# Start-up rework of the two-layer gated convolution: tensor-engine warm-up, weight preparation split by slot offset, earlier first group-0 visits, reordered first loads

A Trainium2 kernel in raw Bass, reviewed for correctness before it was run.

## The reference

~~~python
import numpy as np
import jax
import jax.numpy as jnp
def _softmax(x, axis=-1):
    return jax.nn.softmax(x, axis=axis)
def _gelu(x):
    return jax.nn.gelu(x, approximate=True)
def _silu(x):
    return jax.nn.silu(x)
def _sigmoid(x):
    return jax.nn.sigmoid(x)
def _layernorm(x, axis=-1, eps=1e-05):
    m = jnp.mean(x, axis=axis, keepdims=True)
    v = jnp.var(x, axis=axis, keepdims=True)
    return (x - m) / jnp.sqrt(v + eps)
def _scatter_add(tgt, idx, src, axis=0):
    return tgt.at[idx].add(src)
def _segment_sum(src, seg, n):
    return jax.ops.segment_sum(src, seg, n)
kernel_name = 'mk_conv_seq_d1_conv_nchw256_r4_849ad8'
def setup_inputs(seed: int=0):
    np.random.seed(seed)
    _w = jnp.asarray
    def _rec_inputs():
        import jax
        import jax.numpy as jnp
        _gk = jax.random.key(seed)
        x = -0.0003957 + 1 * jax.random.normal(jax.random.fold_in(_gk, 1), (16, 64, 56, 56), jnp.float32)
        return x
    x = _rec_inputs()
    def _L0_conv_setup():
        import jax, jax.numpy as jnp
        import numpy as np
        EPS = 1e-05
        CG_GROUPS = 4
        CG_ALPHA = 2.0
        def conv3x3(x, w, stride=1):
            return jax.lax.conv_general_dilated(x, w, window_strides=(stride, stride), padding=((1, 1), (1, 1)), dimension_numbers=('NCHW', 'OIHW', 'NCHW'))
        def qconv_cg(x, w, theta):
            cin = x.shape[1]
            base = cin // CG_GROUPS
            yp = conv3x3(x[:, :base], w[:, :base])
            yr = conv3x3(x[:, base:], w[:, base:])
            d = jax.nn.sigmoid(CG_ALPHA * (yp - theta[None, :, None, None]))
            return yp + d * yr
        def bn(x, gamma, beta, mean, var):
            inv = gamma * jax.lax.rsqrt(var + EPS)
            return x * inv[None, :, None, None] + (beta - mean * inv)[None, :, None, None]
        key = jax.random.key(seed)
        k0, k1, k2 = jax.random.split(key, 3)
        C = 64
        x = jax.random.normal(k0, (16, C, 56, 56), jnp.float32)
        scale = 1.0 / np.sqrt(C * 9)
        w_a = jax.random.normal(k1, (C, C, 3, 3), jnp.float32) * scale
        w_b = jax.random.normal(k2, (C, C, 3, 3), jnp.float32) * scale
        z = jnp.zeros((C,), jnp.float32)
        o = jnp.ones((C,), jnp.float32)
        return dict(x=x, w_a=w_a, theta_a=z, gamma_a=o, beta_a=z, mean_a=z, var_a=o, w_b=w_b, theta_b=z, gamma_b=o, beta_b=z, mean_b=z, var_b=o)
    _L0_conv_all = _L0_conv_setup()
    _L0_conv_in = {k: v for k, v in _L0_conv_all.items() if k in ('w_a', 'theta_a', 'gamma_a', 'beta_a', 'mean_a', 'var_a', 'w_b', 'theta_b', 'gamma_b', 'beta_b', 'mean_b', 'var_b')}
    del _L0_conv_all
    return {'x': x, 'L0_conv_w_a': _L0_conv_in['w_a'], 'L0_conv_theta_a': _L0_conv_in['theta_a'], 'L0_conv_gamma_a': _L0_conv_in['gamma_a'], 'L0_conv_beta_a': _L0_conv_in['beta_a'], 'L0_conv_mean_a': _L0_conv_in['mean_a'], 'L0_conv_var_a': _L0_conv_in['var_a'], 'L0_conv_w_b': _L0_conv_in['w_b'], 'L0_conv_theta_b': _L0_conv_in['theta_b'], 'L0_conv_gamma_b': _L0_conv_in['gamma_b'], 'L0_conv_beta_b': _L0_conv_in['beta_b'], 'L0_conv_mean_b': _L0_conv_in['mean_b'], 'L0_conv_var_b': _L0_conv_in['var_b']}
def reference(x, L0_conv_w_a, L0_conv_theta_a, L0_conv_gamma_a, L0_conv_beta_a, L0_conv_mean_a, L0_conv_var_a, L0_conv_w_b, L0_conv_theta_b, L0_conv_gamma_b, L0_conv_beta_b, L0_conv_mean_b, L0_conv_var_b):
    import jax
    import jax.numpy as jnp
    def _L0_conv_ref(x, w_a, theta_a, gamma_a, beta_a, mean_a, var_a, w_b, theta_b, gamma_b, beta_b, mean_b, var_b):
        import jax, jax.numpy as jnp
        import numpy as np
        EPS = 1e-05
        CG_GROUPS = 4
        CG_ALPHA = 2.0
        def conv3x3(x, w, stride=1):
            return jax.lax.conv_general_dilated(x, w, window_strides=(stride, stride), padding=((1, 1), (1, 1)), dimension_numbers=('NCHW', 'OIHW', 'NCHW'))
        def qconv_cg(x, w, theta):
            cin = x.shape[1]
            base = cin // CG_GROUPS
            yp = conv3x3(x[:, :base], w[:, :base])
            yr = conv3x3(x[:, base:], w[:, base:])
            d = jax.nn.sigmoid(CG_ALPHA * (yp - theta[None, :, None, None]))
            return yp + d * yr
        def bn(x, gamma, beta, mean, var):
            inv = gamma * jax.lax.rsqrt(var + EPS)
            return x * inv[None, :, None, None] + (beta - mean * inv)[None, :, None, None]
        h = jax.nn.relu(bn(qconv_cg(x, w_a, theta_a), gamma_a, beta_a, mean_a, var_a))
        h = bn(qconv_cg(h, w_b, theta_b), gamma_b, beta_b, mean_b, var_b)
        return jax.nn.relu(x + h)
    def _gn(v, G=32, eps=1e-05):
        B_, C_, H_, W_ = v.shape
        g = v.reshape(B_, G, C_ // G, H_, W_)
        m = jnp.mean(g, axis=(2, 3, 4), keepdims=True)
        s = jnp.var(g, axis=(2, 3, 4), keepdims=True)
        return ((g - m) / jnp.sqrt(s + eps)).reshape(v.shape)
    def _ln_c(v, eps=1e-06):
        m = jnp.mean(v, axis=1, keepdims=True)
        s = jnp.var(v, axis=1, keepdims=True)
        return (v - m) / jnp.sqrt(s + eps)
    def _ln_t(v, eps=1e-05):
        m = jnp.mean(v, axis=-1, keepdims=True)
        s = jnp.var(v, axis=-1, keepdims=True)
        return (v - m) / jnp.sqrt(s + eps)
    def _to_tokens(v):
        B_, C_, H_, W_ = v.shape
        return v.reshape(B_, C_, H_ * W_).transpose(0, 2, 1)
    def _from_tokens(t, like):
        B_, C_, H_, W_ = like.shape
        return t.transpose(0, 2, 1).reshape(B_, C_, H_, W_)
    x = _L0_conv_ref(x, L0_conv_w_a, L0_conv_theta_a, L0_conv_gamma_a, L0_conv_beta_a, L0_conv_mean_a, L0_conv_var_a, L0_conv_w_b, L0_conv_theta_b, L0_conv_gamma_b, L0_conv_beta_b, L0_conv_mean_b, L0_conv_var_b)
    return x
_drawn_inputs = setup_inputs
def setup_inputs(seed=0):
    import zlib
    import numpy as np
    out = dict(_drawn_inputs(seed))
    spreads = {'L0_conv_theta_a': (0.0, 0.428),
     'L0_conv_gamma_a': (1.0, 0.2),
     'L0_conv_beta_a': (0.0, 0.1),
     'L0_conv_mean_a': (0.0, 0.1),
     'L0_conv_var_a': (1.0, 0.2),
     'L0_conv_theta_b': (0.0, 0.352),
     'L0_conv_gamma_b': (1.0, 0.2),
     'L0_conv_beta_b': (0.0, 0.1),
     'L0_conv_mean_b': (0.0, 0.1),
     'L0_conv_var_b': (1.0, 0.2)}
    factors = {}
    for name, (base, spread) in spreads.items():
        noise = np.random.default_rng([zlib.crc32(name.encode()), seed]).standard_normal(out[name].shape)
        drawn = base * np.exp(spread * noise) if base else spread * noise
        out[name] = jnp.asarray(drawn.astype(out[name].dtype))
    for name, factor in factors.items():
        out[name] = (out[name] * factor).astype(out[name].dtype)
    return out
~~~

## The kernel before

This version passed the check below.

~~~python
from contextlib import ExitStack
import concourse.bass as bass
from concourse import mybir
ALU = mybir.AluOpType
ACT = mybir.ActivationFunctionType
F32 = mybir.dt.float32
F32R = mybir.dt.float32r
P = 128
EPS = 1e-5
ALPHA = 2.0
GROUPS = 4
TAPS = 3
BANK = 512
GR = 16
ROWS = 2 * GR
BLK, BLK_B = 8, 9
YR_BANKS, YP_BANKS = 5, 3
ROUND = 4
TURNS = ((0, 1, 2, 3), (0, 3, 2, 1), (1, 0, 3, 2), (2, 1, 0, 3))
OFFSET = (20, 0, 6, 12)
FIRST_GROUP = (1, 2, 3, 1)
LAST_GROUP = (3, 1, 2, 3)
XH_IMGS, X_IMGS, H_IMGS, OUT_IMGS, MIX = 4, 6, 4, 2, 4
MARGIN = 8
AHEAD, SOON = 6, 4
def gated_conv_pair_kernel(nc, x, w_a, theta_a, gamma_a, beta_a, mean_a, var_a,
                           w_b, theta_b, gamma_b, beta_b, mean_b, var_b, out):
    B, C, H, W = x.shape
    assert C == GROUPS * GR and GROUPS * ROWS == P and B % 2 == 0
    SLOTS = H // 2
    XS = SLOTS + 1
    PITCH = W + 1
    HALF = BLK // 2
    HRING = H_IMGS * XS
    assert BLK_B * PITCH - 1 <= BANK and SLOTS == 3 * BLK + HALF and B % H_IMGS == 0
    A_PAIR = 7
    NA = B // 2 * A_PAIR
    b_blocks = [(ring * HRING + t, min(BLK_B, HRING - t))
                for ring in range(B // H_IMGS) for t in range(0, HRING, BLK_B)]
    NB = len(b_blocks)
    assert all(k >= BLK for t, k in b_blocks)
    def a_slots(n):
        pair, r = divmod(n, A_PAIR)
        if r == A_PAIR - 1:
            return [(2 * pair, 3 * BLK, HALF), (2 * pair + 1, 3 * BLK, HALF)]
        return [(2 * pair + r // 3, r % 3 * BLK, BLK)]
    def a_of(img, slot):
        return img // 2 * A_PAIR + (A_PAIR - 1 if slot >= 3 * BLK else img % 2 * 3 + slot // BLK)
    def a_needed(m):
        t, k = b_blocks[m]
        places = [divmod(t, XS) for t in range(t, t + k + 1) if t < B * XS]
        return max(a_of(img, s - 1) for img, s in places if s) + 1
    def b_pieces(m):
        t, n = b_blocks[m]
        col, cut = 0, []
        while n:
            k = min(n, X_IMGS * XS - t % (X_IMGS * XS), OUT_IMGS * XS - t % (OUT_IMGS * XS))
            cut.append((col, t, k))
            col, t, n = col + k * W, t + k, n - k
        return cut
    def b_done(img, slot=XS):
        return sum(t < XS * img + slot for t, k in b_blocks)
    order, place = [], {}
    for n in range(NA + NB):
        na = sum(kind == "a" for kind, m in order)
        nb = len(order) - na
        ready = nb < NB and na >= a_needed(nb) and place["a", a_needed(nb) - 1] + MARGIN <= n
        blk = ("b", nb) if na == NA or ready and order[-1][0] == "a" else ("a", na)
        place[blk] = n
        order.append(blk)
    TOTAL = len(order)
    assert TOTAL % ROUND == 0
    def visits(g, b):
        return b // ROUND * ROUND + TURNS[g].index(b % ROUND) + 1
    def group_before(g, b):
        if g in (0, FIRST_GROUP[b % ROUND]):
            return None
        return g - 1 if g > 1 else GROUPS - 1
    def slots_of(blk):
        kind, n = blk
        return b_blocks[n][1] if kind == "b" else BLK
    def leading(blk):
        return 0 if slots_of(blk) == BLK_B else 1
    CHUNKS = ((0, BLK + 1), (BLK + 1, 2 * BLK + 1), (2 * BLK + 1, XS))
    def chunk_of(n):
        pair, r = divmod(n, A_PAIR)
        return None if r == A_PAIR - 1 else (2 * pair + r // 3, r % 3)
    def chunks_needed(n):
        pair, r = divmod(n, A_PAIR)
        return 6 * pair + min(r + 1, 6)
    with ExitStack() as ctx:
        def sb(name, shape, dt=F32):
            return ctx.enter_context(nc.sbuf_tensor(name, shape, dt))
        def sem(name):
            return ctx.enter_context(nc.semaphore(name))
        x32 = sb("x32", [P, X_IMGS * XS, W])
        x_hi = sb("x_hi", [P, XH_IMGS, 1 + XS * PITCH + 1], F32R)
        x_lo = sb("x_lo", [P, XH_IMGS, 1 + XS * PITCH + 1], F32R)
        h_hi = sb("h_hi", [P, 1 + (HRING + 1) * PITCH + 1], F32R)
        h_lo = sb("h_lo", [P, 1 + (HRING + 1) * PITCH + 1], F32R)
        mix = sb("mix", [P, MIX, BLK_B * W])
        rows_out = sb("rows_out", [P, OUT_IMGS * XS, W])
        w_nat = [sb(f"w_nat{k}", [C, C, TAPS, TAPS]) for k in range(2)]
        w_pad = [sb(f"w_pad{k}", [C, TAPS + 1, TAPS, C, 2]) for k in range(2)]
        w_hi = [sb(f"w_hi{k}", [P, 2 * TAPS, P], F32R) for k in range(2)]
        w_lo = [sb(f"w_lo{k}", [P, 2 * TAPS, P], F32R) for k in range(2)]
        ident = sb("ident", [C, C])
        prm_rows = sb("prm_rows", [10, C])
        prm_dup = sb("prm_dup", [10, C, 2])
        prm = sb("prm", [P, 2, 5])
        veps = sb("veps", [P, 2])
        rvar = sb("rvar", [P, 2])
        rstd0 = sb("rstd0", [P, 2])
        sq = sb("sq", [P, 2])
        corr = sb("corr", [P, 2])
        rstd = sb("rstd", [P, 2])
        inv = sb("inv", [P, 2])
        mi = sb("mi", [P, 2])
        shift = sb("shift", [P, 2])
        gate_bias = sb("gate_bias", [P, 2])
        psum_flat = ctx.enter_context(nc.psum_tensor("acc", [P, 8 * BANK], F32))
        psum = psum_flat[:].rearrange("p (b n) -> p b n", n=BANK)
        w_landed = [sem(f"w_landed{c}") for c in "ab"]
        prm_landed = sem("prm_landed")
        ident_ready = sem("ident_ready")
        wpad_ready = sem("wpad_ready")
        wpad_odd_ready = sem("wpad_odd_ready")
        wt_ready = sem("wt_ready")
        whi_ready = sem("whi_ready")
        wlo_ready = sem("wlo_ready")
        prmdup_ready = sem("prmdup_ready")
        prmT_ready = sem("prmT_ready")
        rvar_ready = sem("rvar_ready")
        rstd0_ready = sem("rstd0_ready")
        prm_chain = sem("prm_chain")
        consts_ready = sem("consts_ready")
        xpads_zero = sem("xpads_zero")
        xcols_zero = sem("xcols_zero")
        hpads_zero = sem("hpads_zero")
        x_first = sem("x_first")
        x_landed = [sem(f"x_landed{n}") for n in range(X_IMGS)]
        xhi_ready = sem("xhi_ready")
        xlo_ready = sem("xlo_ready")
        visit_done = [sem(f"visit_done{g}") for g in range(GROUPS)]
        gate_ready = sem("gate_ready")
        gated_ready = sem("gated_ready")
        mixed_ready = sem("mixed_ready")
        h_ready = sem("h_ready")
        hhi_ready = sem("hhi_ready")
        hlo_ready = sem("hlo_ready")
        resid_ready = sem("resid_ready")
        out_ready = sem("out_ready")
        out_stored = [sem(f"out_stored{n}") for n in range(OUT_IMGS)]
        def slots(tile, t, k):
            return tile[:, 1 + t * PITCH:1 + (t + k) * PITCH].rearrange("p (s w) -> p s w", w=PITCH)
        def rows_of(bank, blk):
            first, k = bank * BANK, slots_of(blk)
            if leading(blk):
                at = psum_flat[:, first:first + k * PITCH]
            elif bank:
                at = psum_flat[:, first - 1:first - 1 + k * PITCH]
            else:
                return psum_flat[:, 0:k * PITCH].rearrange("p (s w) -> p s w", w=PITCH)[:, :, :W]
            return at.rearrange("p (s w) -> p s w", w=PITCH)[:, :, 1:]
        def yr_rows(b):
            return rows_of(b % YR_BANKS, order[b])
        def yp_rows(b):
            return rows_of(YR_BANKS + b % YP_BANKS, order[b])
        def mixed(b):
            return mix[:, b % MIX, 0:slots_of(order[b]) * W]
        def mix_rows(b):
            return mixed(b).rearrange("p (s w) -> p s w", w=W)
        def in_middle(tile, n):
            parts = a_slots(n)
            img, s, k = parts[0]
            t = (img % H_IMGS) * XS + 1 + s
            if len(parts) == 1:
                return slots(tile, t, k)[:, :, 1:1 + W]
            pair = slots(tile, (img % H_IMGS) * XS, 2 * XS).rearrange("p (i s) w -> p i s w", i=2)
            return pair[:, :, 1 + s:1 + s + k, 1:1 + W]
        def as_block(tile, n):
            if len(a_slots(n)) == 1:
                return tile.rearrange("p (s w) -> p s w", w=W)
            return tile.rearrange("p (i s w) -> p i s w", i=2, w=W)
        def x_chunk(img, c):
            s0, s1 = CHUNKS[c]
            t = (img % X_IMGS) * XS
            return x32[:, t + s0:t + s1, :]
        def split_chunk(tile, img, c):
            s0, s1 = CHUNKS[c]
            return slots(tile[:, img % XH_IMGS], s0, s1 - s0)[:, :, 1:1 + W]
        block = ctx.enter_context(nc.Block())
        x_rows = x.rearrange("b c (s q) w -> b q c s w", q=2)
        out_rows = out.rearrange("b c (s q) w -> b q c s w", q=2)
        def rows_at(tile, slot0, dram, img, q, s0, s1):
            if q == 0:
                lo, hi, back = max(s0, 1), s1, 1
            else:
                lo, hi, back = s0, min(s1, SLOTS), 0
            return tile[q:P:2, slot0 + lo:slot0 + hi, :], dram[img, 1 - q, :, lo - back:hi - back, :]
        def load_x(eng, img, s0, s1, done, parities=(0, 1)):
            for q in parities:
                to, src = rows_at(x32, (img % X_IMGS) * XS, x_rows, img, q, s0, s1)
                eng.dma_start(to, src).then_inc(done, 16)
        @block.sync
        def _(sp):
            def store(img, s0=0, s1=XS):
                sp.wait_ge(out_ready, b_done(img, s1))
                for q in range(2):
                    got, to = rows_at(rows_out, (img % OUT_IMGS) * XS, out_rows, img, q, s0, s1)
                    sp.dma_start(to, got).then_inc(out_stored[img % OUT_IMGS], 16)
            sp.dma_start(w_nat[0][:].rearrange("o i a b -> o (i a b)"),
                         w_a.rearrange("o i a b -> o (i a b)")).then_inc(w_landed[0], 16)
            sp.wait_ge(xpads_zero, 1)
            load_x(sp, 0, 0, BLK + 1, x_first, (0,))
            sp.dma_start(w_nat[1][:].rearrange("o i a b -> o (i a b)"),
                         w_b.rearrange("o i a b -> o (i a b)")).then_inc(w_landed[1], 16)
            load_x(sp, 0, BLK + 1, XS, x_landed[0])
            sp.wait_ge(xpads_zero, 2)
            for img in range(1, X_IMGS):
                load_x(sp, img, 0, XS, x_landed[img])
            for img in range(B):
                if img + X_IMGS < B:
                    sp.wait_ge(resid_ready, b_done(img))
                    load_x(sp, img + X_IMGS, 0, XS, x_landed[img % X_IMGS])
                if img < B - 1:
                    store(img)
            ends = [t + k - XS * (B - 1) for t, k in b_blocks[-4:]]
            for s0, s1 in zip([0] + ends, ends):
                store(B - 1, s0, s1)
            sp.wait_ge(out_stored[0], 32 * (B // OUT_IMGS))
            sp.wait_ge(out_stored[1], 32 * (B // OUT_IMGS + len(ends) - 1))
        @block.gpsimd
        def _(pool):
            nc.gpsimd.memset(ident[:], 0.0).then_inc(ident_ready, 1)
            pool.wait_ge(ident_ready, 1)
            nc.gpsimd.affine_select(out=ident[:], in_=ident[:], compare_op=ALU.not_equal, fill=1.0,
                                    base=0, pattern=[[-1, C]], channel_multiplier=1
                                    ).then_inc(ident_ready, 1)
            rows = [theta_a, gamma_a, beta_a, mean_a, var_a, theta_b, gamma_b, beta_b, mean_b, var_b]
            for n, v in enumerate(rows):
                pool.dma_start(prm_rows[n:n + 1, :], v.rearrange("(a c) -> a c", a=1)
                               ).then_inc(prm_landed, 16)
            for n, t in enumerate((h_hi, h_lo)):
                nc.gpsimd.memset(t[:, 0:1].bitcast(F32), 0.0)
                nc.gpsimd.memset(t[:, 1::PITCH].bitcast(F32), 0.0).then_inc(hpads_zero, 1)
                pool.wait_ge(hpads_zero, 2 * n + 1)
                nc.gpsimd.memset(slots(t, 0, HRING + 1)[:, 0:HRING + 1:XS, :].bitcast(F32), 0.0
                                 ).then_inc(hpads_zero, 1)
        @block.tensor
        def _(pe):
            def weights(k, bank):
                pe.wait_ge(wpad_ready, 3 * k + 3)
                pe.wait_ge(wpad_odd_ready, k + 1)
                for c in range(2):
                    for dx in range(TAPS):
                        tap = c * TAPS + dx
                        to = psum[:, bank + tap // 4, tap % 4 * P:(tap % 4 + 1) * P]
                        to = to.rearrange("p (c q) -> p q c", q=2)
                        for mq in range(2):
                            last = pe.transpose(
                                to[:, mq], w_pad[k][:, 2 * c - mq + 1, dx].rearrange("o i q -> o (i q)"),
                                ident[:])
                last.then_inc(wt_ready, 1)
            pe.wait_ge(ident_ready, 2)
            weights(0, 6)
            def moving(blk, part, c, dx, g):
                kind, n = blk
                rows = slice(g * ROWS, (g + 1) * ROWS)
                back = 1 - leading(blk)
                if kind == "a":
                    tile = (x_hi, x_lo)[part]
                    parts = a_slots(n)
                    img, s, k = parts[0]
                    at = back + (s + c) * PITCH + dx
                    if len(parts) == 1:
                        return tile[rows, img % XH_IMGS, at:at + k * PITCH]
                    return tile[rows, img % XH_IMGS:img % XH_IMGS + 2, at:at + k * PITCH]
                t, k = b_blocks[n]
                at = back + (t % HRING + c) * PITCH + dx
                return (h_hi, h_lo)[part][rows, at:at + k * PITCH - back]
            def sums(bank, blk):
                kind, n = blk
                to = psum[:, bank, 0:slots_of(blk) * PITCH - 1 + leading(blk)]
                if kind == "a" and len(a_slots(n)) == 2:
                    return to.rearrange("p (i w) -> p i w", i=2)
                return to
            UNITS = 2 * TAPS * 3
            def unit(g, b, u):
                kind, n = blk = order[b]
                k = 0 if kind == "a" else 1
                kind3, tap = divmod(u, 2 * TAPS)
                part, w = ((0, w_hi[k]), (0, w_lo[k]), (1, w_hi[k]))[kind3]
                c, dx = divmod(tap, TAPS)
                bank = YR_BANKS + b % YP_BANKS if g == 0 else b % YR_BANKS
                alone = g == 0
                return pe.matmul(sums(bank, blk), w[g * ROWS:(g + 1) * ROWS, tap],
                                 moving(blk, part, c, dx, g),
                                 start=(u == 0 and (alone or g == FIRST_GROUP[b % ROUND])),
                                 stop=(u == UNITS - 1 and (alone or g == LAST_GROUP[b % ROUND])))
            for step in range(UNITS * TOTAL + max(OFFSET)):
                if step == 13:
                    pe.wait_ge(wlo_ready, 2)
                    weights(1, 6)
                if step == 16:
                    pe.wait_ge(prmdup_ready, 2)
                    pe.transpose(psum[:, 5, 0:10], prm_dup[:].rearrange("n c q -> n (c q)"),
                                 ident[0:10, 0:10]).then_inc(prmT_ready, 1)
                for g in (1, 2, 3, 0):
                    if not 0 <= step - OFFSET[g] < UNITS * TOTAL:
                        continue
                    visit, u = divmod(step - OFFSET[g], UNITS)
                    b = visit // ROUND * ROUND + TURNS[g][visit % ROUND]
                    kind, n = order[b]
                    if u == 0 and g == FIRST_GROUP[b % ROUND]:
                        if kind == "a":
                            pe.wait_ge(xhi_ready, chunks_needed(n))
                            if n == 0:
                                pe.wait_ge(whi_ready, 1)
                        else:
                            pe.wait_ge(hhi_ready, a_needed(n))
                            if n == 0:
                                pe.wait_ge(hpads_zero, 4)
                        if b >= YR_BANKS:
                            pe.wait_ge(gated_ready, b - YR_BANKS + 1)
                    if b == 0 and g == 1 and u == 4:
                        pe.wait_ge(whi_ready, 2)
                    if b == 0 and g == 1 and u == 2 * TAPS:
                        pe.wait_ge(wlo_ready, 2)
                    if u == 4 * TAPS and g == FIRST_GROUP[b % ROUND]:
                        if kind == "a":
                            pe.wait_ge(xlo_ready, chunks_needed(n))
                        else:
                            pe.wait_ge(hlo_ready, a_needed(n))
                    if u == 0 and group_before(g, b):
                        pe.wait_ge(visit_done[group_before(g, b)], visits(group_before(g, b), b))
                    if g == 0 and u == 0 and b >= YP_BANKS:
                        pe.wait_ge(mixed_ready, b - YP_BANKS + 1)
                    if g == 0 and u == 0 and b == 0:
                        pe.wait_ge(rvar_ready, 1)
                    if g == 0 and u == 0 and b == 1:
                        pe.wait_ge(whi_ready, 4)
                        pe.wait_ge(wlo_ready, 4)
                    mm = unit(g, b, u)
                    if u == UNITS - 1:
                        mm.then_inc(visit_done[g], 1)
        @block.scalar
        def _(act):
            def weights_hi(k, bank):
                act.wait_ge(wt_ready, k + 1)
                for lo, hi in ((0, 4), (4, 6)):
                    nc.scalar.activation(w_hi[k][:, lo:hi].rearrange("p t m -> p (t m)"),
                                         psum[:, bank + lo // 4, 0:(hi - lo) * P], ACT.Copy
                                         ).then_inc(whi_ready, 1)
            def weights_odd(k):
                act.wait_ge(w_landed[k], 16)
                nc.scalar.activation(w_pad[k][:, 0:3, :, :, 1], w_nat[k][:].rearrange("o i a b -> o a b i"),
                                     ACT.Copy).then_inc(wpad_odd_ready, 1)
            def split_hi(img, c):
                if img == 0 and c == 0:
                    act.wait_ge(x_first, 32)
                elif c == (1 if img == 0 else 0):
                    act.wait_ge(x_landed[img % X_IMGS], 32 * (img // X_IMGS + 1))
                nc.scalar.activation(split_chunk(x_hi, img, c), x_chunk(img, c), ACT.Copy
                                     ).then_inc(xhi_ready, 1)
            act.wait_ge(xpads_zero, 1)
            load_x(nc.scalar, 0, 0, BLK + 1, x_first, (1,))
            weights_odd(0)
            act.wait_ge(xcols_zero, 1)
            split_hi(0, 0)
            weights_hi(0, 6)
            weights_odd(1)
            for n in range(1, SOON):
                split_hi(*chunk_of(n))
            weights_hi(1, 6)
            act.wait_ge(rvar_ready, 2)
            nc.scalar.activation(rstd0[:], rvar[:], ACT.Sqrt).then_inc(rstd0_ready, 1)
            for n in range(SOON, AHEAD):
                split_hi(*chunk_of(n))
            act.wait_ge(consts_ready, 1)
            def gate(b):
                kind, n = order[b]
                k = 0 if kind == "a" else 1
                act.wait_ge(visit_done[0], visits(0, b))
                if b >= MIX:
                    was, m = order[b - MIX]
                    if was == "a":
                        act.wait_ge(hlo_ready, m + 1)
                    else:
                        act.wait_ge(resid_ready, m + 1)
                nc.scalar.activation(mix_rows(b), yp_rows(b), ACT.Sigmoid, scale=ALPHA,
                                     bias=gate_bias[:, k:k + 1]).then_inc(gate_ready, 1)
            def finish(b):
                kind, n = order[b]
                if kind == "a":
                    act.wait_ge(mixed_ready, b + 1)
                    nc.scalar.activation(mixed(b), mixed(b), ACT.Relu, scale=inv[:, 0:1],
                                         bias=shift[:, 0:1]).then_inc(h_ready, 1)
                    if n == 0:
                        act.wait_ge(hpads_zero, 4)
                    act.wait_ge(h_ready, n + 1)
                    nc.scalar.activation(in_middle(h_hi, n), as_block(mixed(b), n), ACT.Copy
                                         ).then_inc(hhi_ready, 1)
                    return
                act.wait_ge(resid_ready, n + 1)
                for col, t, s in b_pieces(n):
                    at = t % (OUT_IMGS * XS)
                    rows = rows_out[:, at:at + s, :]
                    last = nc.scalar.activation(rows, rows, ACT.Relu, bias=shift[:, 1:2])
                last.then_inc(out_ready, 1)
            def split_ahead(b):
                kind, n = order[b]
                if kind == "a" and n + AHEAD < NA and chunk_of(n + AHEAD):
                    split_hi(*chunk_of(n + AHEAD))
            for b in range(0, TOTAL, ROUND):
                gate(b)
                split_ahead(b)
                gate(b + 1)
                split_ahead(b + 1)
                finish(b)
                gate(b + 2)
                finish(b + 1)
                finish(b + 2)
                split_ahead(b + 2)
                gate(b + 3)
                finish(b + 3)
                split_ahead(b + 3)
        @block.vector
        def _(dve):
            def zero_x_pads(lo, hi):
                pads = x32[:, lo * XS:hi * XS].rearrange("p (i s) w -> p i s w", s=XS)
                nc.vector.memset(pads[:, :, 0:XS:XS - 1, :], 0.0).then_inc(xpads_zero, 1)
            zero_x_pads(0, 1)
            zero_x_pads(1, X_IMGS)
            for t in (x_hi, x_lo):
                nc.vector.memset(t[:, :, 0].bitcast(F32), 0.0)
                last = nc.vector.memset(t[:, :, 1::PITCH].bitcast(F32), 0.0)
            last.then_inc(xcols_zero, 1)
            def weights_even(k):
                for q in range(2):
                    nc.vector.memset(w_pad[k][:, TAPS * q, :, :, q], 0.0).then_inc(wpad_ready, 1)
                dve.wait_ge(w_landed[k], 16)
                nc.vector.tensor_copy(w_pad[k][:, 1:4, :, :, 0], w_nat[k][:].rearrange("o i a b -> o a b i")
                                      ).then_inc(wpad_ready, 1)
            weights_even(0)
            def weights_lo(k, bank):
                dve.wait_ge(whi_ready, 2 * k + 2)
                for lo, hi in ((0, 4), (4, 6)):
                    part = w_hi[k][:, lo:hi].rearrange("p t m -> p (t m)")
                    nc.vector.tensor_tensor(w_lo[k][:, lo:hi].rearrange("p t m -> p (t m)"),
                                            psum[:, bank + lo // 4, 0:(hi - lo) * P], part.bitcast(F32),
                                            ALU.subtract).then_inc(wlo_ready, 1)
            chain = [0]
            def link(ins):
                chain[0] += 1
                ins.then_inc(prm_chain, 1)
                dve.wait_ge(prm_chain, chain[0])
            def batch_norms():
                dve.wait_ge(prmT_ready, 1)
                nc.vector.tensor_copy(prm[:].rearrange("p k n -> p (k n)"), psum[:, 5, 0:10]
                                      ).then_inc(rvar_ready, 1)
                dve.wait_ge(rvar_ready, 1)
                theta, gamma, beta, mean, var = (prm[:, :, n] for n in range(5))
                link(nc.vector.tensor_scalar(veps[:], var, EPS, None, ALU.add))
                nc.vector.reciprocal(rvar[:], veps[:]).then_inc(rvar_ready, 1)
                dve.wait_ge(rstd0_ready, 1)
                link(nc.vector.tensor_tensor(sq[:], rstd0[:], rstd0[:], ALU.mult))
                link(nc.vector.tensor_tensor(corr[:], sq[:], veps[:], ALU.mult))
                link(nc.vector.tensor_scalar(corr[:], corr[:], -0.5, 1.5, ALU.mult, ALU.add))
                link(nc.vector.tensor_tensor(rstd[:], rstd0[:], corr[:], ALU.mult))
                link(nc.vector.tensor_tensor(inv[:], gamma, rstd[:], ALU.mult))
                link(nc.vector.tensor_tensor(mi[:], mean, inv[:], ALU.mult))
                link(nc.vector.tensor_tensor(shift[:], beta, mi[:], ALU.subtract))
                nc.vector.tensor_scalar(gate_bias[:], theta, -ALPHA, None, ALU.mult
                                        ).then_inc(consts_ready, 1)
            split = [0]
            def split_lo(img, c):
                split[0] += 1
                dve.wait_ge(xhi_ready, split[0])
                nc.vector.tensor_tensor(split_chunk(x_lo, img, c), x_chunk(img, c),
                                        split_chunk(x_hi, img, c).bitcast(F32), ALU.subtract
                                        ).then_inc(xlo_ready, 1)
            weights_even(1)
            weights_lo(0, 6)
            split_lo(0, 0)
            dve.wait_ge(prm_landed, 160)
            for q in range(2):
                nc.vector.tensor_copy(prm_dup[:, :, q], prm_rows[:]).then_inc(prmdup_ready, 1)
            for n in range(1, SOON):
                split_lo(*chunk_of(n))
            weights_lo(1, 6)
            batch_norms()
            for n in range(SOON, AHEAD):
                split_lo(*chunk_of(n))
            def mix_sums(b):
                dve.wait_ge(gate_ready, b + 1)
                last = LAST_GROUP[b % ROUND]
                dve.wait_ge(visit_done[last], visits(last, b))
                nc.vector.tensor_tensor(mix_rows(b), mix_rows(b), yr_rows(b), ALU.mult).then_inc(gated_ready, 1)
                dve.wait_ge(gated_ready, b + 1)
                nc.vector.tensor_tensor(mix_rows(b), mix_rows(b), yp_rows(b), ALU.add).then_inc(mixed_ready, 1)
                if order[b][0] == "b":
                    residual(b)
            def residual(b):
                n, m = order[b][1], mixed(b)
                dve.wait_ge(mixed_ready, b + 1)
                for col, t, s in b_pieces(n):
                    img = t // XS
                    if img >= OUT_IMGS:
                        dve.wait_ge(out_stored[img % OUT_IMGS], 32 * (img // OUT_IMGS))
                    if (t + s - 1) // XS >= OUT_IMGS and (t + s - 1) // XS != img:
                        nxt = (t + s - 1) // XS
                        dve.wait_ge(out_stored[nxt % OUT_IMGS], 32 * (nxt // OUT_IMGS))
                    at, xt = t % (OUT_IMGS * XS), t % (X_IMGS * XS)
                    last = nc.vector.scalar_tensor_tensor(
                        rows_out[:, at:at + s, :].rearrange("p s w -> p (s w)"),
                        m[:, col:col + s * W], inv[:, 1:2],
                        x32[:, xt:xt + s, :].rearrange("p s w -> p (s w)"), ALU.mult, ALU.add)
                last.then_inc(resid_ready, 1)
            def low_parts(b):
                kind, n = order[b]
                if kind == "b":
                    return
                dve.wait_ge(hhi_ready, n + 1)
                nc.vector.tensor_tensor(in_middle(h_lo, n), as_block(mixed(b), n),
                                        in_middle(h_hi, n).bitcast(F32), ALU.subtract
                                        ).then_inc(hlo_ready, 1)
            def split_ahead(b):
                kind, n = order[b]
                if kind == "a" and n + AHEAD < NA and chunk_of(n + AHEAD):
                    split_lo(*chunk_of(n + AHEAD))
            for b in range(0, TOTAL, ROUND):
                split_ahead(b)
                mix_sums(b)
                split_ahead(b + 1)
                mix_sums(b + 1)
                low_parts(b)
                mix_sums(b + 2)
                low_parts(b + 1)
                low_parts(b + 2)
                split_ahead(b + 2)
                mix_sums(b + 3)
                low_parts(b + 3)
                split_ahead(b + 3)
_PARAMS = [f"L0_conv_{n}_{c}" for c in "ab" for n in ("w", "theta", "gamma", "beta", "mean", "var")]
_INS = ["x"] + _PARAMS
def kernel(**inputs):
    import numpy as _np
    import concourse.bacc as _bacc
    from concourse import mybir as _mybir
    from concourse.bass_utils import run_bass_kernel_spmd as _run
    nc = _bacc.Bacc("TRN2", target_bir_lowering=False, num_devices=1)
    arrays, args = {}, []
    for name in _INS:
        a = _np.ascontiguousarray(inputs[name])
        arrays[f"in_{name}_dram"] = a
        args.append(nc.dram_tensor(f"in_{name}_dram", a.shape, _mybir.dt.from_np(a.dtype), kind="ExternalInput").ap())
    shape = inputs["x"].shape
    args.append(nc.dram_tensor("out_0_dram", shape, _mybir.dt.from_np(_np.dtype("float32")), kind="ExternalOutput").ap())
    gated_conv_pair_kernel(nc, *args)
    r = _run(nc, [arrays], core_ids=[0])
    return r.results[0]["out_0_dram"]
~~~

## The change

The change shortens the start of the kernel. Ten matmuls on a zeroed stretch of `h_lo`, then filler matmuls in row groups 2 and 3, keep the tensor engine busy until real work exists. Weight preparation is cut into two halves per convolution so that the first matmuls need only half of layer a's weights, and layer b's preparation moves to bank 4. Group 0 starts its first three visits at once, and image 1's first chunk is loaded ahead of `w_b` so that block 3 does not wait for a whole image.

~~~diff
--- before.py
+++ after.py
@@ -17,8 +17,10 @@
 YR_BANKS, YP_BANKS = 5, 3
 ROUND = 4
 TURNS = ((0, 1, 2, 3), (0, 3, 2, 1), (1, 0, 3, 2), (2, 1, 0, 3))
 OFFSET = (20, 0, 6, 12)
+EARLY = 3
+WARM = 10
 FIRST_GROUP = (1, 2, 3, 1)
 LAST_GROUP = (3, 1, 2, 3)
 XH_IMGS, X_IMGS, H_IMGS, OUT_IMGS, MIX = 4, 6, 4, 2, 4
 MARGIN = 8
@@ -124,8 +126,10 @@
         prm_landed = sem("prm_landed")
         ident_ready = sem("ident_ready")
         wpad_ready = sem("wpad_ready")
         wpad_odd_ready = sem("wpad_odd_ready")
+        zeros_ready = sem("zeros_ready")
+        warm_done = sem("warm_done")
         wt_ready = sem("wt_ready")
         whi_ready = sem("whi_ready")
         wlo_ready = sem("wlo_ready")
         prmdup_ready = sem("prmdup_ready")
@@ -212,13 +216,15 @@
             sp.dma_start(w_nat[0][:].rearrange("o i a b -> o (i a b)"),
                          w_a.rearrange("o i a b -> o (i a b)")).then_inc(w_landed[0], 16)
             sp.wait_ge(xpads_zero, 1)
             load_x(sp, 0, 0, BLK + 1, x_first, (0,))
+            load_x(sp, 0, BLK + 1, XS, x_landed[0])
+            sp.wait_ge(xpads_zero, 2)
+            load_x(sp, 1, 0, BLK + 1, x_first)
             sp.dma_start(w_nat[1][:].rearrange("o i a b -> o (i a b)"),
                          w_b.rearrange("o i a b -> o (i a b)")).then_inc(w_landed[1], 16)
-            load_x(sp, 0, BLK + 1, XS, x_landed[0])
-            sp.wait_ge(xpads_zero, 2)
-            for img in range(1, X_IMGS):
+            load_x(sp, 1, BLK + 1, XS, x_landed[1])
+            for img in range(2, X_IMGS):
                 load_x(sp, img, 0, XS, x_landed[img])
             for img in range(B):
                 if img + X_IMGS < B:
                     sp.wait_ge(resid_ready, b_done(img))
@@ -231,8 +237,9 @@
             sp.wait_ge(out_stored[0], 32 * (B // OUT_IMGS))
             sp.wait_ge(out_stored[1], 32 * (B // OUT_IMGS + len(ends) - 1))
         @block.gpsimd
         def _(pool):
+            nc.gpsimd.memset(h_lo[:, 0:BANK].bitcast(F32), 0.0).then_inc(zeros_ready, 1)
             nc.gpsimd.memset(ident[:], 0.0).then_inc(ident_ready, 1)
             pool.wait_ge(ident_ready, 1)
             nc.gpsimd.affine_select(out=ident[:], in_=ident[:], compare_op=ALU.not_equal, fill=1.0,
                                     base=0, pattern=[[-1, C]], channel_multiplier=1
@@ -241,30 +248,36 @@
             for n, v in enumerate(rows):
                 pool.dma_start(prm_rows[n:n + 1, :], v.rearrange("(a c) -> a c", a=1)
                                ).then_inc(prm_landed, 16)
             for n, t in enumerate((h_hi, h_lo)):
+                if t is h_lo:
+                    pool.wait_ge(zeros_ready, 1)
+                    pool.wait_ge(warm_done, 1)
                 nc.gpsimd.memset(t[:, 0:1].bitcast(F32), 0.0)
                 nc.gpsimd.memset(t[:, 1::PITCH].bitcast(F32), 0.0).then_inc(hpads_zero, 1)
                 pool.wait_ge(hpads_zero, 2 * n + 1)
                 nc.gpsimd.memset(slots(t, 0, HRING + 1)[:, 0:HRING + 1:XS, :].bitcast(F32), 0.0
                                  ).then_inc(hpads_zero, 1)
         @block.tensor
         def _(pe):
-            def weights(k, bank):
-                pe.wait_ge(wpad_ready, 3 * k + 3)
-                pe.wait_ge(wpad_odd_ready, k + 1)
-                for c in range(2):
-                    for dx in range(TAPS):
-                        tap = c * TAPS + dx
-                        to = psum[:, bank + tap // 4, tap % 4 * P:(tap % 4 + 1) * P]
-                        to = to.rearrange("p (c q) -> p q c", q=2)
-                        for mq in range(2):
-                            last = pe.transpose(
-                                to[:, mq], w_pad[k][:, 2 * c - mq + 1, dx].rearrange("o i q -> o (i q)"),
-                                ident[:])
+            def weights(k, c, bank):
+                pe.wait_ge(wpad_ready, 4 * k + 3 + c)
+                pe.wait_ge(wpad_odd_ready, 2 * k + 1 + c)
+                for dx in range(TAPS):
+                    to = psum[:, bank, dx * P:(dx + 1) * P].rearrange("p (c q) -> p q c", q=2)
+                    for mq in range(2):
+                        last = pe.transpose(
+                            to[:, mq], w_pad[k][:, 2 * c - mq + 1, dx].rearrange("o i q -> o (i q)"),
+                            ident[:])
                 last.then_inc(wt_ready, 1)
+            pe.wait_ge(zeros_ready, 1)
+            for n in range(WARM):
+                mm = pe.matmul(psum[:, 0, :], h_lo[:, 0:P], h_lo[:, 0:BANK], start=True, stop=True)
+            mm.then_inc(warm_done, 1)
             pe.wait_ge(ident_ready, 2)
-            weights(0, 6)
+            for c in range(2):
+                weights(0, c, 6 + c)
+            pe.wait_ge(warm_done, 1)
             def moving(blk, part, c, dx, g):
                 kind, n = blk
                 rows = slice(g * ROWS, (g + 1) * ROWS)
                 back = 1 - leading(blk)
@@ -285,8 +298,9 @@
                 if kind == "a" and len(a_slots(n)) == 2:
                     return to.rearrange("p (i w) -> p i w", i=2)
                 return to
             UNITS = 2 * TAPS * 3
+            SPARE = BLK * PITCH
             def unit(g, b, u):
                 kind, n = blk = order[b]
                 k = 0 if kind == "a" else 1
                 kind3, tap = divmod(u, 2 * TAPS)
@@ -297,20 +311,33 @@
                 return pe.matmul(sums(bank, blk), w[g * ROWS:(g + 1) * ROWS, tap],
                                  moving(blk, part, c, dx, g),
                                  start=(u == 0 and (alone or g == FIRST_GROUP[b % ROUND])),
                                  stop=(u == UNITS - 1 and (alone or g == LAST_GROUP[b % ROUND])))
-            for step in range(UNITS * TOTAL + max(OFFSET)):
-                if step == 13:
-                    pe.wait_ge(wlo_ready, 2)
-                    weights(1, 6)
-                if step == 16:
+            def begins(g, visit):
+                return UNITS * visit + (0 if g == 0 and visit < EARLY else OFFSET[g])
+            steps = {}
+            for g in (1, 2, 3, 0):
+                for visit in range(TOTAL):
+                    for u in range(UNITS):
+                        steps.setdefault(begins(g, visit) + u, []).append((g, visit, u))
+            for step in sorted(steps):
+                if step == 20:
                     pe.wait_ge(prmdup_ready, 2)
-                    pe.transpose(psum[:, 5, 0:10], prm_dup[:].rearrange("n c q -> n (c q)"),
+                    pe.transpose(psum[:, 7, 0:10], prm_dup[:].rearrange("n c q -> n (c q)"),
                                  ident[0:10, 0:10]).then_inc(prmT_ready, 1)
-                for g in (1, 2, 3, 0):
-                    if not 0 <= step - OFFSET[g] < UNITS * TOTAL:
-                        continue
-                    visit, u = divmod(step - OFFSET[g], UNITS)
+                if step in (30, 50):
+                    c = (30, 50).index(step)
+                    if c:
+                        pe.wait_ge(wlo_ready, 3)
+                    weights(1, c, 4)
+                for g in (2, 3):
+                    if step < OFFSET[g]:
+                        if step == 0:
+                            pe.wait_ge(xhi_ready, 1)
+                            pe.wait_ge(whi_ready, 1)
+                        pe.matmul(psum[:, g - 1, 0:SPARE], w_hi[0][g * ROWS:(g + 1) * ROWS, 0],
+                                  x_hi[g * ROWS:(g + 1) * ROWS, 0, 1:1 + SPARE], start=True, stop=True)
+                for g, visit, u in steps[step]:
                     b = visit // ROUND * ROUND + TURNS[g][visit % ROUND]
                     kind, n = order[b]
                     if u == 0 and g == FIRST_GROUP[b % ROUND]:
                         if kind == "a":
@@ -322,9 +349,9 @@
                             if n == 0:
                                 pe.wait_ge(hpads_zero, 4)
                         if b >= YR_BANKS:
                             pe.wait_ge(gated_ready, b - YR_BANKS + 1)
-                    if b == 0 and g == 1 and u == 4:
+                    if b == 0 and g == 1 and u == TAPS:
                         pe.wait_ge(whi_ready, 2)
                     if b == 0 and g == 1 and u == 2 * TAPS:
                         pe.wait_ge(wlo_ready, 2)
                     if u == 4 * TAPS and g == FIRST_GROUP[b % ROUND]:
@@ -335,49 +362,53 @@
                     if u == 0 and group_before(g, b):
                         pe.wait_ge(visit_done[group_before(g, b)], visits(group_before(g, b), b))
                     if g == 0 and u == 0 and b >= YP_BANKS:
                         pe.wait_ge(mixed_ready, b - YP_BANKS + 1)
-                    if g == 0 and u == 0 and b == 0:
+                    if g == 0 and u == 0 and b == 1:
+                        pe.wait_ge(wlo_ready, 2)
+                    if g == 0 and u == 0 and b == 2:
                         pe.wait_ge(rvar_ready, 1)
-                    if g == 0 and u == 0 and b == 1:
+                    if u == 0 and b == 4 and g == FIRST_GROUP[0]:
                         pe.wait_ge(whi_ready, 4)
                         pe.wait_ge(wlo_ready, 4)
                     mm = unit(g, b, u)
                     if u == UNITS - 1:
                         mm.then_inc(visit_done[g], 1)
         @block.scalar
         def _(act):
-            def weights_hi(k, bank):
-                act.wait_ge(wt_ready, k + 1)
-                for lo, hi in ((0, 4), (4, 6)):
-                    nc.scalar.activation(w_hi[k][:, lo:hi].rearrange("p t m -> p (t m)"),
-                                         psum[:, bank + lo // 4, 0:(hi - lo) * P], ACT.Copy
-                                         ).then_inc(whi_ready, 1)
+            def weights_hi(k, c, bank):
+                act.wait_ge(wt_ready, 2 * k + c + 1)
+                nc.scalar.activation(w_hi[k][:, c * TAPS:(c + 1) * TAPS].rearrange("p t m -> p (t m)"),
+                                     psum[:, bank, 0:TAPS * P], ACT.Copy).then_inc(whi_ready, 1)
             def weights_odd(k):
                 act.wait_ge(w_landed[k], 16)
-                nc.scalar.activation(w_pad[k][:, 0:3, :, :, 1], w_nat[k][:].rearrange("o i a b -> o a b i"),
-                                     ACT.Copy).then_inc(wpad_odd_ready, 1)
+                for lo, hi in ((0, 2), (2, 3)):
+                    nc.scalar.activation(w_pad[k][:, lo:hi, :, :, 1],
+                                         w_nat[k][:, :, lo:hi].rearrange("o i a b -> o a b i"),
+                                         ACT.Copy).then_inc(wpad_odd_ready, 1)
             def split_hi(img, c):
-                if img == 0 and c == 0:
-                    act.wait_ge(x_first, 32)
-                elif c == (1 if img == 0 else 0):
+                if img < 2 and c == 0:
+                    act.wait_ge(x_first, 32 * (img + 1))
+                elif c == (1 if img < 2 else 0):
                     act.wait_ge(x_landed[img % X_IMGS], 32 * (img // X_IMGS + 1))
                 nc.scalar.activation(split_chunk(x_hi, img, c), x_chunk(img, c), ACT.Copy
                                      ).then_inc(xhi_ready, 1)
             act.wait_ge(xpads_zero, 1)
             load_x(nc.scalar, 0, 0, BLK + 1, x_first, (1,))
             weights_odd(0)
             act.wait_ge(xcols_zero, 1)
             split_hi(0, 0)
-            weights_hi(0, 6)
-            weights_odd(1)
+            for c in range(2):
+                weights_hi(0, c, 6 + c)
             for n in range(1, SOON):
                 split_hi(*chunk_of(n))
-            weights_hi(1, 6)
             act.wait_ge(rvar_ready, 2)
             nc.scalar.activation(rstd0[:], rvar[:], ACT.Sqrt).then_inc(rstd0_ready, 1)
+            weights_odd(1)
+            weights_hi(1, 0, 4)
             for n in range(SOON, AHEAD):
                 split_hi(*chunk_of(n))
+            weights_hi(1, 1, 4)
             act.wait_ge(consts_ready, 1)
             def gate(b):
                 kind, n = order[b]
                 k = 0 if kind == "a" else 1
@@ -439,26 +470,27 @@
             def weights_even(k):
                 for q in range(2):
                     nc.vector.memset(w_pad[k][:, TAPS * q, :, :, q], 0.0).then_inc(wpad_ready, 1)
                 dve.wait_ge(w_landed[k], 16)
-                nc.vector.tensor_copy(w_pad[k][:, 1:4, :, :, 0], w_nat[k][:].rearrange("o i a b -> o a b i")
-                                      ).then_inc(wpad_ready, 1)
+                for lo, hi in ((0, 1), (1, 3)):
+                    nc.vector.tensor_copy(w_pad[k][:, lo + 1:hi + 1, :, :, 0],
+                                          w_nat[k][:, :, lo:hi].rearrange("o i a b -> o a b i")
+                                          ).then_inc(wpad_ready, 1)
             weights_even(0)
-            def weights_lo(k, bank):
-                dve.wait_ge(whi_ready, 2 * k + 2)
-                for lo, hi in ((0, 4), (4, 6)):
-                    part = w_hi[k][:, lo:hi].rearrange("p t m -> p (t m)")
-                    nc.vector.tensor_tensor(w_lo[k][:, lo:hi].rearrange("p t m -> p (t m)"),
-                                            psum[:, bank + lo // 4, 0:(hi - lo) * P], part.bitcast(F32),
-                                            ALU.subtract).then_inc(wlo_ready, 1)
+            def weights_lo(k, c, bank):
+                dve.wait_ge(whi_ready, 2 * k + c + 1)
+                part = w_hi[k][:, c * TAPS:(c + 1) * TAPS].rearrange("p t m -> p (t m)")
+                nc.vector.tensor_tensor(w_lo[k][:, c * TAPS:(c + 1) * TAPS].rearrange("p t m -> p (t m)"),
+                                        psum[:, bank, 0:TAPS * P], part.bitcast(F32),
+                                        ALU.subtract).then_inc(wlo_ready, 1)
             chain = [0]
             def link(ins):
                 chain[0] += 1
                 ins.then_inc(prm_chain, 1)
                 dve.wait_ge(prm_chain, chain[0])
             def batch_norms():
                 dve.wait_ge(prmT_ready, 1)
-                nc.vector.tensor_copy(prm[:].rearrange("p k n -> p (k n)"), psum[:, 5, 0:10]
+                nc.vector.tensor_copy(prm[:].rearrange("p k n -> p (k n)"), psum[:, 7, 0:10]
                                       ).then_inc(rvar_ready, 1)
                 dve.wait_ge(rvar_ready, 1)
                 theta, gamma, beta, mean, var = (prm[:, :, n] for n in range(5))
                 link(nc.vector.tensor_scalar(veps[:], var, EPS, None, ALU.add))
@@ -479,20 +511,23 @@
                 dve.wait_ge(xhi_ready, split[0])
                 nc.vector.tensor_tensor(split_chunk(x_lo, img, c), x_chunk(img, c),
                                         split_chunk(x_hi, img, c).bitcast(F32), ALU.subtract
                                         ).then_inc(xlo_ready, 1)
-            weights_even(1)
-            weights_lo(0, 6)
+            for c in range(2):
+                weights_lo(0, c, 6 + c)
             split_lo(0, 0)
+            split_lo(*chunk_of(1))
             dve.wait_ge(prm_landed, 160)
             for q in range(2):
                 nc.vector.tensor_copy(prm_dup[:, :, q], prm_rows[:]).then_inc(prmdup_ready, 1)
-            for n in range(1, SOON):
+            for n in range(2, SOON):
                 split_lo(*chunk_of(n))
-            weights_lo(1, 6)
             batch_norms()
+            weights_even(1)
+            weights_lo(1, 0, 4)
             for n in range(SOON, AHEAD):
                 split_lo(*chunk_of(n))
+            weights_lo(1, 1, 4)
             def mix_sums(b):
                 dve.wait_ge(gate_ready, b + 1)
                 last = LAST_GROUP[b % ROUND]
                 dve.wait_ge(visit_done[last], visits(last, b))
~~~

## The check

The check is the build for the chip, then a run in the instruction-level simulator with its race detector on. The run must end, and the outputs must be finite and agree with the reference within bounds. The ways it can end:

A. it passes
B. a data race: two accesses to the same memory (SBUF, PSUM or DRAM) that nothing orders, a PSUM bank conflict among them
C. a semaphore race: a wait that different increments can meet, or an increment or clear that is not ordered with a wait and can change what the wait sees
D. deadlock or hang: instructions wait on each other for ever, whether the build finds the cycle, the simulator stops, or the run times out
E. NaN or inf turns up in an output or on the way
F. wrong values: finite, but they differ from the reference by more than the check allows
G. a read of memory that was never written or still holds another tile's data, or an access out of bounds
H. the build refuses the kernel: no space, an operand or instruction that the hardware rules do not allow, or a check of the builder such as low-precision accumulation
I. the chip stops the program with an error

## The review, before the run

Sizes: XS=29, PITCH=57, UNITS=18, 56 a-blocks, 52 b-blocks, TOTAL=108.

**Least trusted: `x_first`.** It used to receive two DMAs, 16 each: image 0's chunk 0, one parity from SP and one from ACT. Its only wait was for 32, the full total. SP now also issues `load_x(sp, 1, 0, BLK + 1, x_first)`, two more DMAs, so the total is 64. ACT waits `act.wait_ge(x_first, 32 * (img + 1))`: 32 for image 0, 64 for image 1.

Between image 0's loads and image 1's, SP waits only for `xpads_zero` 2, a DVE memset. Nothing makes SP wait until image 0's chunk has landed, or until ACT's parity-1 DMA has even been issued. All four DMAs can be in flight together.

The value 32 can therefore come from SP's parity 0 (16) plus 16 from image 1, with ACT's DMA still writing x32. FIFO completion on SP's queue would not help, because SP alone can supply 48. `split_hi(0, 0)` could then read x32 rows that have not landed. The Trainium skill's page "DMA: Bandwidth & Descriptors" warns of this: with two DMAs in flight on one semaphore, the later one's early completions fill the earlier one's count.

Simulated timing may well deliver the right data, but the wait does not identify its increments. The other DMA semaphores avoid this. `x_landed[n]` is refilled only after `resid_ready`, `out_stored` is chained through `out_ready`, and `w_landed` and `prm_landed` are awaited at their full totals. The wait for 64 is a full total and safe.

**Warm-up.** The pool memset of `h_lo[:, 0:BANK]` precedes the PE read through `zeros_ready`. The pool's pad memsets of `h_lo` wait for `warm_done`. DVE's first `h_lo` write follows `hhi_ready`, which follows `hpads_zero` 4. The warm matmuls write bank 0, and PE waits for `warm_done` before block 0 uses it. Safe.

**Filler matmuls.** Group 2 writes bank 1 in steps 0–5 and group 3 writes bank 2 in steps 0–11. The same row groups then start blocks 1 and 2 there with `start=True`. Operands are `w_hi` tap 0 (`whi_ready` 1) and x_hi columns 1..456, slots 0–7 (`xhi_ready` 1, pads behind `xcols_zero`). Safe.

**Weight counts.** `wpad_ready` reaches 4 per layer and `wpad_odd_ready` 2; PE waits for 3, 4, 7, 8 and 1, 2, 3, 4. For c=0 the transposes read w_pad rows 0–1, for c=1 rows 2–3, which are the pieces those counts cover. `wt_ready`, `whi_ready` and `wlo_ready` each reach 4, one per half.

**Banks.**
- Banks 6 and 7 hold layer a's weights. Block 1 takes bank 6 after `wlo_ready` 2.
- Bank 7 takes the parameter transpose at step 20, after `wlo_ready` 2 at step 6. Block 2 takes it after `rvar_ready` 1.
- Bank 4 holds layer b's halves at steps 30 and 50, the second after `wlo_ready` 3. Block 4 enters at step 72 after `whi_ready` and `wlo_ready` 4.
- Group 0's visit 3 starts at step 74 on bank 5 after `mixed_ready` 1.

**Early group 0.** Its operands are covered by earlier PE waits: block 1 by `xhi_ready` 2 at step 6 and `xlo_ready` 2 at step 18; block 2 by 3 at steps 12 and 24.

**Deadlock.** Step 20 needs `prmdup_ready`, which DVE reaches after two x splits. Step 24 needs `xlo_ready` 3 and step 30 needs `xlo_ready` 4; both precede `batch_norms`. `batch_norms` needs only step 20's transpose and ACT's Sqrt. Step 30's `weights_even(1)` and `weights_odd(1)` follow it; step 50 needs step 30's results. No cycle found.

**Shapes and numerics.** Each weight half fills 384 of 512 columns. The arithmetic is unchanged, and every block's `start=True` falls on its first real writer. Image 1's pads are zeroed before its early load.

Chances: A 14%, B 11%, C 67%, D 2%, E 1%, F 1%, G 2%, H 1%, I 1%.

Forecast: C.

## The result

The version failed with a semaphore race.

~~~text
SemaphoreRace: Activation (I-8693) waits for semaphore $120 x_first >= 32, which can be met by Activation (I-8687) (incremented it to 16), SP (I-54) (incremented it to 32) and also by SP (I-58) (incremented it to 48), SP (I-59) (incremented it to 64): on hardware the wait may pass after either.
~~~

## The repair

A later version passed the same check. Against the failing version:

~~~diff
--- before.py
+++ after.py
@@ -141,7 +141,7 @@
         xpads_zero = sem("xpads_zero")
         xcols_zero = sem("xcols_zero")
         hpads_zero = sem("hpads_zero")
-        x_first = sem("x_first")
+        x_first = [sem(f"x_first{n}") for n in range(2)]
         x_landed = [sem(f"x_landed{n}") for n in range(X_IMGS)]
         xhi_ready = sem("xhi_ready")
         xlo_ready = sem("xlo_ready")
@@ -216,10 +216,10 @@
             sp.dma_start(w_nat[0][:].rearrange("o i a b -> o (i a b)"),
                          w_a.rearrange("o i a b -> o (i a b)")).then_inc(w_landed[0], 16)
             sp.wait_ge(xpads_zero, 1)
-            load_x(sp, 0, 0, BLK + 1, x_first, (0,))
+            load_x(sp, 0, 0, BLK + 1, x_first[0], (0,))
             load_x(sp, 0, BLK + 1, XS, x_landed[0])
             sp.wait_ge(xpads_zero, 2)
-            load_x(sp, 1, 0, BLK + 1, x_first)
+            load_x(sp, 1, 0, BLK + 1, x_first[1])
             sp.dma_start(w_nat[1][:].rearrange("o i a b -> o (i a b)"),
                          w_b.rearrange("o i a b -> o (i a b)")).then_inc(w_landed[1], 16)
             load_x(sp, 1, BLK + 1, XS, x_landed[1])
@@ -387,13 +387,13 @@
                                          ACT.Copy).then_inc(wpad_odd_ready, 1)
             def split_hi(img, c):
                 if img < 2 and c == 0:
-                    act.wait_ge(x_first, 32 * (img + 1))
+                    act.wait_ge(x_first[img], 32)
                 elif c == (1 if img < 2 else 0):
                     act.wait_ge(x_landed[img % X_IMGS], 32 * (img // X_IMGS + 1))
                 nc.scalar.activation(split_chunk(x_hi, img, c), x_chunk(img, c), ACT.Copy
                                      ).then_inc(xhi_ready, 1)
             act.wait_ge(xpads_zero, 1)
-            load_x(nc.scalar, 0, 0, BLK + 1, x_first, (1,))
+            load_x(nc.scalar, 0, 0, BLK + 1, x_first[0], (1,))
             weights_odd(0)
             act.wait_ge(xcols_zero, 1)
             split_hi(0, 0)
~~~

## Why

**The fault.** In the failing version the semaphore `x_first` counts two different arrivals.

Image 0's first chunk adds 32 in all. SP issues `load_x(sp, 0, 0, BLK + 1, x_first, (0,))`, which is one parity and 16. ACT issues `load_x(nc.scalar, 0, 0, BLK + 1, x_first, (1,))`, which is the other parity and 16.

The change adds `load_x(sp, 1, 0, BLK + 1, x_first)`, which loads image 1's first chunk. Its two parities add 32 more, so the total is 64.

ACT then waits with `act.wait_ge(x_first, 32 * (img + 1))`. For image 0 that is 32, half of what can arrive.

**The order of events.** On SP the image 1 loads follow image 0's parity 0 load, the two `x_landed[0]` loads and `sp.wait_ge(xpads_zero, 2)`. That wait concerns a DVE memset and says nothing about any load landing. No line makes SP hold image 1's loads until ACT has passed its wait for 32, or until ACT's own load has landed. So four DMAs can be in flight on one semaphore.

**The message, piece by piece.**
- The wait it names, `x_first >= 32`, can only be the one in `split_hi(0, 0)`, since the other wait on `x_first` asks for 64.
- In the simulated order ACT's load brought the count to 16 and SP's I-54 brought it to 32. Those are image 0's two parities, the intended pair.
- SP's I-58 and I-59, which brought it to 48 and 64, are the two image 1 loads. If the numbers run on without gaps, I-55 to I-57 fit the two `x_landed[0]` loads and the wait after them.

The checker objects because another order is allowed: two of SP's loads can make 32 while ACT's parity 1 load is still writing x32.

Before the change the same wait was sound. `x_first` received only two loads, so 32 was its full total. The wait for image 0 kept its value while its semaphore gained other sources. The new wait for 64 is a full total, and the message does not name it.

**The repair.** `x_first = [sem(f"x_first{n}") for n in range(2)]` gives images 0 and 1 a semaphore each. The three `load_x` calls pass `x_first[0]` or `x_first[1]`, and the wait becomes `act.wait_ge(x_first[img], 32)`. On each semaphore 32 is again everything that will ever arrive, from exactly the loads the wait means.

This is a cure: after it, `split_hi(0, 0)` cannot pass before both parities of image 0's chunk have landed. It does not delay image 1's loads, so the reordering is kept. All five changed lines belong to it.

The repair touches none of the rest of the start-up rework: the warm-up matmuls, the fillers, the split weights and the bank moves. The later version passed with them as they were.

**Not settled.** The message reports that the wait could be met in two ways, not that wrong data was read. The run shows no output values. A repair that made SP wait for image 0's chunk before issuing image 1's loads would also separate the increments, at a cost in overlap (not run).

## On a chip

It could do harm: the Trainium skill's page "DMA: Bandwidth & Descriptors" says that a DMA's engines finish independently, each adding to the semaphore, and records stale partitions read on trn2 when two DMAs in flight shared one semaphore. Here `split_hi(0, 0)` could read x32 rows not yet loaded, and `split_lo(0, 0)`, which waits only for `xhi_ready`, would inherit the early pass. How often the timing would allow it is not shown.

## The review in hindsight

The review named the cause and chose the right letter. The deciding step was to list every source of `x_first` and compare the total, 64, with the first wait: "The value 32 can therefore come from SP's parity 0 (16) plus 16 from image 1, with ACT's DMA still writing x32."

Before that it had looked for something that would hold image 1's loads back and found only the wait on `xpads_zero`, a memset. It also separated the safe wait, 64, from the unsafe one, 32, and the message names only the latter. It kept 11% for a data race. Outside `x_first`, the repair left alone the areas it found safe, and the later version passed with them.

## What to carry to other kernels

When a load is moved earlier and reuses an existing semaphore, add up all increments that semaphore can now receive and compare the sum with every wait on it. A wait for less than the total is sound only if something orders the later increments after the ones it counts; a wait on an unrelated memset does not. Loads that can be in flight together and are awaited separately should each have their own semaphore, so that one load's increments cannot meet the wait for another.
